# A change to a kernel

A Trainium2 kernel in Tile for eight cores. Each change is traced through the code before it is run; then its result is given, and at the end why.

## The inputs

From the reference program:

~~~python
kernel_name = 'mk_seq_preln_d1_jaxref_r8_b267dd'
~~~

The reference program's inputs, by name, type and shape, before any split over the cores:

~~~text
L0_attn_u: bfloat16 [4, 1024, 128]
L0_attn_nu_log: bfloat16 [64]
L0_attn_theta_log: bfloat16 [64]
L0_attn_gamma_log: bfloat16 [64]
L0_attn_B_re: bfloat16 [64, 128]
L0_attn_B_im: bfloat16 [64, 128]
L0_attn_C_re: bfloat16 [128, 64]
L0_attn_C_im: bfloat16 [128, 64]
L0_attn_D: bfloat16 [128, 128]
L0_ffn_ln1_w: bfloat16 [128]
L0_ffn_ln2_w: bfloat16 [128]
L0_ffn_wq: bfloat16 [128, 128]
L0_ffn_wk: bfloat16 [128, 128]
L0_ffn_wv: bfloat16 [128, 128]
L0_ffn_wo: bfloat16 [128, 128]
L0_ffn_gate_w: bfloat16 [8, 128]
L0_ffn_w1: bfloat16 [8, 256, 128]
L0_ffn_w2: bfloat16 [8, 128, 256]
L0_ffn_w3: bfloat16 [8, 256, 128]
~~~

## The kernel

This version passes the check below. Lines that stand in the diff are not repeated here, as marked.

~~~python
import math
from concourse import mybir, bass
import concourse.tile as tile
# ... lines 4 to 57 stand in the diff
        nc.sync.dma_start_transpose(out=w1T[:], in_=g("L0_ffn_w1").rearrange("e i h -> (e i) h"))
# ... lines 59 to 102 stand in the diff
        V.tensor_scalar(fq[:, 0:1], ep[:, 1:2], 1.0 / (2 * math.pi), None, ALU.mult)
        V.tensor_tensor(fq[:, 1:2], fq[:, 0:1], sgn[:, 0:1], ALU.mult)
        ph = cp.tile([128, 2, 257], F32, name="ph")
        V.tensor_scalar(ph[:, 0, :], tio[:], fq[:, 0:1], 0.25, ALU.mult, ALU.add)
        V.tensor_scalar(ph[:, 1, :], tio[:], fq[:, 1:2], None, ALU.mult)
        rn = cp.tile([128, 2, 257], F32, name="rn")
        V.tensor_scalar(rn[:], ph[:], MAGIC, -MAGIC, ALU.add, ALU.add)
# ... lines 110 to 142 stand in the diff
            V.bn_stats(st[:], src)
            V.bn_aggr(dst, st[:])
        ylast = [None]
        def quarter(k):
# ... lines 147 to 171 stand in the diff
            else:
                pi = psM.tile([128, 1], F32, name="pi", tag="m")
                T.matmul(pi[:], rot[:], ylast[0][:, 255:256], start=True, stop=True)
                ini = wp.tile([128, 1], F32, name="ini")
                V.tensor_copy(ini[:], pi[:])
# ... lines 177 to 268 stand in the diff
            ix = wp.tile([128, 8], dt.uint32, name="ix")
            V.max(mx[:], lg[:])
            V.max_index(ix[:], mx[:], lg[:])
            ixf = wp.tile([128, 2], F32, name="ixf")
            V.tensor_copy(ixf[:], ix[:, 0:2])
            dd = wp.tile([128, 1], F32, name="dd")
            V.tensor_tensor(dd[:], mx[:, 1:2], mx[:, 0:1], ALU.subtract)
            ee = wp.tile([128, 1], F32, name="ee")
            G.tensor_tensor(ee[:], ebase[:], dd[:], ALU.pow)
            rw = wp.tile([128, 2], F32, name="rw")
            V.tensor_scalar(rw[:, 0:1], ee[:], 1.0, 2.0, ALU.add, ALU.mult)
            V.reciprocal(rw[:, 0:1], rw[:, 0:1])
            V.tensor_tensor(rw[:, 1:2], rw[:, 0:1], ee[:], ALU.mult)
            g0 = wp.tile([128, 8], F32, name="g0")
# ... lines 283 to 301 stand in the diff
                for b in range(4):
# ... lines 303 to 333 stand in the diff
~~~

## The check

Each version is built for the chip and then run in the instruction-level simulator with its race detector on. The run must end, and the outputs must be finite and agree with the reference within bounds. A version can fail by a data race, a semaphore race, a deadlock, NaN or inf, wrong values, a read of memory that it has not written, or a refusal by the build. The simulator fills memory that was never written with NaN and refuses most reads of bytes that still belong to an earlier tile. Tile gives a tile its slot at its first write; tiles of one tag take their slots in the order in which the code first writes them, while other ready work may be reordered; a deadlock over slots is found when the kernel is built.

## Change 1, to the kernel above

~~~diff
--- before.py
+++ after.py
@@ -4,54 +4,55 @@
 dt = mybir.dt
 AF = mybir.ActivationFunctionType
 ALU = mybir.AluOpType
-F32, F16, BF = dt.float32, dt.float16, dt.bfloat16
-C0 = 68.0
+F32, F32R, F16, BF = dt.float32, dt.float32r, dt.float16, dt.bfloat16
 EPS = 1e-5
 MAGIC = 12582912.0
 def input_shard_spec():
     return {"L0_attn_u": (("core_a", "core_b"), None, None)}
+SCALE = 8.0 ** -0.5
+CROW = -141.5
+ZLO, ZHI = 1e-27, 1e36
 def kernel(tc, ins, outs):
     nc = tc.nc
     out = outs[0]
     g = lambda n: ins[n]
     from contextlib import ExitStack
+    X = mybir.AxisListType.X
     with ExitStack() as es:
         cp = es.enter_context(tc.sbuf_pool(name="cp", bufs=1))
         wp = es.enter_context(tc.sbuf_pool(name="wp", bufs=2))
-        ppool = es.enter_context(tc.sbuf_pool(name="pp", bufs=20))
+        ppool = es.enter_context(tc.sbuf_pool(name="pp", bufs=12))
         psS = es.enter_context(tc.psum_pool(name="psS", bufs=2))
         psM = es.enter_context(tc.psum_pool(name="psM", bufs=3))
         psO = es.enter_context(tc.psum_pool(name="psO", bufs=1))
         V, A, G, T = nc.vector, nc.scalar, nc.gpsimd, nc.tensor
         hv = V.partition_id() % 2
+        ht = T.partition_id() % 2
         ut = cp.tile([128, 8, 128], BF, name="ut")
         uv = g("L0_attn_u").rearrange("o (t p) f -> (o p) t f", p=128)
-        for k in range(4):
-            nc.sync.dma_start(out=ut[:, 2 * k:2 * k + 2, :], in_=uv[:, 2 * k:2 * k + 2, :])
-        prm = cp.tile([128, 4], BF, name="prm")
-        for i, n in enumerate(("L0_attn_nu_log", "L0_attn_theta_log", "L0_attn_gamma_log")):
-            for hf in range(2):
-                A.dma_start(out=prm[64 * hf:64 * hf + 64, i:i + 1], in_=g(n)[:].unsqueeze(1))
-        bT = cp.tile([128, 2, 128], BF, name="bT")
-        nc.sync.dma_start_transpose(out=bT[:, 0, 0:64], in_=g("L0_attn_B_re")[:])
-        nc.sync.dma_start_transpose(out=bT[:, 0, 64:128], in_=g("L0_attn_B_im")[:])
-        nc.sync.dma_start_transpose(out=bT[:, 1, 0:64], in_=g("L0_attn_B_im")[:])
-        nc.sync.dma_start_transpose(out=bT[:, 1, 64:128], in_=g("L0_attn_B_re")[:])
-        dT = cp.tile([128, 128], BF, name="dT")
-        nc.sync.dma_start_transpose(out=dT[:], in_=g("L0_attn_D")[:])
-        cst = cp.tile([128, 2, 128], BF, name="cst")
-        A.dma_start(out=cst[:, 0, 0:64], in_=g("L0_attn_C_re")[:])
-        A.dma_start(out=cst[:, 0, 64:128], in_=g("L0_attn_C_im")[:])
-        A.dma_start(out=cst[:, 1, 0:64], in_=g("L0_attn_C_im")[:])
-        A.dma_start(out=cst[:, 1, 64:128], in_=g("L0_attn_C_re")[:])
-        lnw = cp.tile([128, 2], BF, name="lnw")
-        A.dma_start(out=lnw[:, 0:1], in_=g("L0_ffn_ln1_w")[:].unsqueeze(1))
-        A.dma_start(out=lnw[:, 1:2], in_=g("L0_ffn_ln2_w")[:].unsqueeze(1))
-        gw = cp.tile([8, 128], BF, name="gw")
-        A.dma_start(out=gw[:], in_=g("L0_ffn_gate_w")[:])
-        qkv = cp.tile([128, 4, 128], BF, name="qkv")
-        for i, n in enumerate(("wk", "wq", "wv", "wo")):
-            nc.sync.dma_start_transpose(out=qkv[:, i, :], in_=g("L0_ffn_" + n)[:])
+        prow = cp.tile([16, 128], BF, name="prow")
+        brow = cp.tile([128, 128], BF, name="brow")
+        cst = cp.tile([128, 3, 64], BF, name="cst")
+        drow = cp.tile([128, 128], BF, name="drow")
+        arow = cp.tile([128, 4, 128], BF, name="arow")
+        nc.sync.dma_start(out=ut[:, 0:2, :], in_=uv[:, 0:2, :])
+        for i, n in enumerate(("nu_log", "theta_log", "gamma_log")):
+            A.dma_start(out=prow[i:i + 1, :].rearrange("p (a n) -> p a n", a=2),
+                        in_=g("L0_attn_" + n)[:].unsqueeze(0).unsqueeze(1).to_broadcast([1, 2, 64]))
+        nc.sync.dma_start(out=brow[0:64, :], in_=g("L0_attn_B_re")[:])
+        nc.sync.dma_start(out=brow[64:128, :], in_=g("L0_attn_B_im")[:])
+        G.dma_start(out=prow[3:4, :], in_=g("L0_ffn_ln1_w")[:].unsqueeze(0))
+        G.dma_start(out=prow[4:5, :], in_=g("L0_ffn_ln2_w")[:].unsqueeze(0))
+        G.dma_start(out=prow[5:13, :], in_=g("L0_ffn_gate_w")[:])
+        nc.sync.dma_start(out=arow[:, 0, :], in_=g("L0_ffn_wk")[:])
+        nc.sync.dma_start(out=arow[:, 1, :], in_=g("L0_ffn_wq")[:])
+        nc.sync.dma_start(out=ut[:, 2:8, :], in_=uv[:, 2:8, :])
+        A.dma_start(out=cst[:, 0, :], in_=g("L0_attn_C_re")[:])
+        A.dma_start(out=cst[:, 1, :], in_=g("L0_attn_C_im")[:])
+        A.dma_start(out=cst[:, 2, :], in_=g("L0_attn_C_re")[:])
+        nc.sync.dma_start(out=drow[:], in_=g("L0_attn_D")[:])
+        nc.sync.dma_start(out=arow[:, 2, :], in_=g("L0_ffn_wv")[:])
+        nc.sync.dma_start(out=arow[:, 3, :], in_=g("L0_ffn_wo")[:])
         w1T = cp.tile([128, 2048], BF, name="w1T")
         w3T = cp.tile([128, 2048], BF, name="w3T")
         w2T = cp.tile([128, 2, 1024], BF, name="w2T")
@@ -59,44 +60,45 @@
         nc.sync.dma_start_transpose(out=w3T[:], in_=g("L0_ffn_w3").rearrange("e i h -> (e i) h"))
         nc.sync.dma_start_transpose(out=w2T[:], in_=g("L0_ffn_w2").rearrange("e h i -> (e h) i"))
         idf = cp.tile([128, 128], F32, name="idf")
-        G.memset(idf[:], 0.0)
+        V.memset(idf[:], 0.0)
         G.affine_select(out=idf[:], in_=idf[:], compare_op=ALU.not_equal, fill=1.0, base=0,
                         pattern=[[-1, 128]], channel_multiplier=1)
-        swp = cp.tile([128, 128], F32, name="swp")
-        G.memset(swp[:], 0.0)
-        G.affine_select(out=swp[:], in_=swp[:], compare_op=ALU.not_equal, fill=1.0, base=64,
-                        pattern=[[-1, 128]], channel_multiplier=1)
-        G.affine_select(out=swp[:], in_=swp[:], compare_op=ALU.not_equal, fill=1.0, base=-64,
-                        pattern=[[-1, 128]], channel_multiplier=1)
-        idh = cp.tile([128, 128], F16, name="idh")
-        V.tensor_copy(idh[:], idf[:])
         idb = cp.tile([128, 128], BF, name="idb")
         V.tensor_copy(idb[:], idf[:])
         tio = cp.tile([128, 257], F32, name="tio")
         G.iota(tio[:], pattern=[[1, 257]], base=0, channel_multiplier=0, allow_small_or_imprecise_dtypes=True)
-        io8 = cp.tile([128, 8], F32, name="io8")
-        G.iota(io8[:], pattern=[[1, 8]], base=0, channel_multiplier=0, allow_small_or_imprecise_dtypes=True)
-        m16 = cp.tile([128, 4, 4], F32, name="m16")
-        G.memset(m16[:], 1.0 / math.sqrt(8.0))
-        G.affine_select(out=m16[:], in_=m16[:], compare_op=ALU.is_ge, fill=0.0, base=0,
-                        pattern=[[-32, 4], [-8, 4]], channel_multiplier=1)
-        G.affine_select(out=m16[:], in_=m16[:], compare_op=ALU.is_ge, fill=0.0, base=7,
-                        pattern=[[32, 4], [8, 4]], channel_multiplier=-1)
-        msk = cp.tile([128, 4], F32, name="msk")
-        V.tensor_reduce(msk[:], m16[:].rearrange("p i g -> p g i"), mybir.AxisListType.X, ALU.add)
-        nhalf = cp.tile([128, 8], F32, name="nhalf")
-        G.memset(nhalf[:], -0.5)
-        ebase = cp.tile([128, 1], F32, name="ebase")
-        G.memset(ebase[:], math.e)
         sgn = cp.tile([128, 2], F32, name="sgn")
         V.memset(sgn[0:64, 0:1], 1.0)
         V.memset(sgn[64:128, 0:1], -1.0)
         V.memset(sgn[0:64, 1:2], -1.0)
         V.memset(sgn[64:128, 1:2], 1.0)
-        nb = cp.tile([128, 1], F32, name="nb")
-        G.memset(nb[:], -C0)
+        wx = cp.tile([128, 2, 4, 128], F32R, name="wx")
+        G.memset(wx[:].bitcast(F32), 0.0)
+        swp = cp.tile([128, 128], F32, name="swp")
+        V.tensor_copy(swp[:].rearrange("p (a b) -> p a b", a=2)[:, 0, :], idf[:, 64:128])
+        V.tensor_copy(swp[:].rearrange("p (a b) -> p a b", a=2)[:, 1, :], idf[:, 0:64])
+        io8 = cp.tile([128, 8], F32, name="io8")
+        G.iota(io8[:], pattern=[[1, 8]], base=0, channel_multiplier=0, allow_small_or_imprecise_dtypes=True)
+        ebase = cp.tile([128, 1], F32, name="ebase")
+        G.memset(ebase[:], math.e)
+        zer = cp.tile([1, 512], BF, name="zer")
+        G.memset(zer[:], 0.0)
+        ones = cp.tile([128, 1], F32, name="ones")
+        G.memset(ones[:], 1.0)
+        V9 = cp.tile([128, 8, 16, 9], F16, name="V9")
+        G.memset(V9[:], 1.0)
+        idr = idf[:].rearrange("p (a r) -> p r a", r=32)
+        ck = cp.tile([128, 3], F32, name="ck")
+        V.tensor_reduce(ck[:, 0:1], idr[:, 16, :], X, ALU.add)
+        V.tensor_reduce(ck[:, 2:3], idr[:, 8:16, :], mybir.AxisListType.XY, ALU.add)
+        V.tensor_scalar(ck[:, 1:2], ck[:, 0:1], CROW, None, ALU.mult)
+        V.tensor_tensor(ck[:, 2:3], ck[:, 0:1], ck[:, 2:3], ALU.subtract)
+        pp = psM.tile([128, 16], BF, name="pp", tag="m")
+        T.transpose(pp[:, 0:13], prow[0:13, :], idb[0:13, 0:13])
+        pcol = cp.tile([128, 16], F32, name="pcol")
+        V.tensor_copy(pcol[:, 0:13], pp[:, 0:13])
         ep = cp.tile([128, 4], F32, name="ep")
-        A.activation(ep[:, 0:3], prm[:, 0:3], AF.Exp)
+        A.activation(ep[:, 0:3], pcol[:, 0:3], AF.Exp)
         rr = cp.tile([128, 1], F32, name="rr")
         A.activation(rr[:], ep[:, 0:1], AF.Exp, scale=-1.0)
         fq = cp.tile([128, 2], F32, name="fq")
@@ -110,33 +112,49 @@
         V.tensor_tensor(ph[:], ph[:], rn[:], ALU.subtract)
         tab = cp.tile([128, 2, 257], F32, name="tab")
         A.activation(tab[:], ph[:], AF.Sin, scale=6.2831850)
+        lnf = cp.tile([128, 2], F32, name="lnf")
+        V.tensor_scalar(lnf[:, 0:1], pcol[:, 3:4], (1.0 + EPS) ** -0.5, None, ALU.mult)
+        V.tensor_copy(lnf[:, 1:2], pcol[:, 4:5])
+        gT = cp.tile([128, 8], F32R, name="gT")
+        V.tensor_copy(gT[:], pcol[:, 5:13])
+        bT = cp.tile([128, 2, 128], F32R, name="bT")
+        pb = psM.tile([128, 128], BF, name="pb", tag="m")
+        T.transpose(pb[:], brow[:], idb[:])
+        V.tensor_copy(bT[:, 0, :], pb[:])
+        V.tensor_copy(bT[:, 1, 0:64], pb[:, 64:128])
+        V.tensor_copy(bT[:, 1, 64:128], pb[:, 0:64])
+        wc = cp.tile([128, 2, 128], F32R, name="wc")
+        gsg = cp.tile([128, 2], F32, name="gsg")
+        dT = cp.tile([128, 128], F32R, name="dT")
         rot = cp.tile([128, 128], F32, name="rot")
-        V.tensor_scalar(rot[:], swp[:], tab[:, 1, 256:257], None, ALU.mult)
-        V.scalar_tensor_tensor(rot[:], idf[:], tab[:, 0, 256:257], rot[:], ALU.mult, ALU.add)
-        wc = cp.tile([128, 2, 128], F16, name="wc")
-        gsg = cp.tile([128, 2], F32, name="gsg")
-        V.tensor_tensor(gsg[:], ep[:, 2:3].to_broadcast([128, 2]), sgn[:], ALU.mult)
-        pc = psM.tile([128, 2, 128], BF, name="pc", tag="m")
-        for i in range(2):
-            T.transpose(pc[:, i, :], cst[:, i, :], idb[:])
-        for i in range(2):
-            V.tensor_scalar(wc[:, i, :], pc[:, i, :], gsg[:, i:i + 1], None, ALU.mult)
-        lnf = cp.tile([128, 2], F32, name="lnf")
-        V.tensor_copy(lnf[:], lnw[:])
-        gT = cp.tile([128, 8], BF, name="gT")
-        pg = psM.tile([128, 8], BF, name="pg", tag="m")
-        T.transpose(pg[:], gw[:], idb[0:8, 0:8])
-        V.tensor_copy(gT[:], pg[:])
-        zT = cp.tile([128, 1024], F16, name="zT")
+        wvo = cp.tile([128, 2, 128], F32R, name="wvo")
+        def late_weights():
+            V.tensor_tensor(gsg[:], ep[:, 2:3].to_broadcast([128, 2]), sgn[:], ALU.mult)
+            pc = psM.tile([128, 2, 128], BF, name="pc", tag="m")
+            for i in range(2):
+                T.transpose(pc[:, i, :], cst[:, i:i + 2, :].rearrange("p a b -> p (a b)"), idb[:])
+            for i in range(2):
+                V.tensor_scalar(wc[:, i, :], pc[:, i, :], gsg[:, i:i + 1], None, ALU.mult)
+            pd = psM.tile([128, 128], BF, name="pd", tag="m")
+            T.transpose(pd[:], drow[:], idb[:])
+            A.copy(dT[:], pd[:])
+            for i in range(2):
+                pq_ = psM.tile([128, 128], BF, name="pq_", tag="m")
+                T.transpose(pq_[:], arow[:, i, :], idb[:])
+                for b in range(2):
+                    A.copy(wx[:, i].rearrange("p s (a r) -> p s a r", r=32)[:, :, :, 8 * b:8 * b + 8],
+                           pq_[:].rearrange("p (a s d) -> p s a d", a=4, s=4))
+            pv_ = psM.tile([128, 2, 128], BF, name="pv_", tag="m")
+            for i in range(2):
+                T.transpose(pv_[:, i, :], arow[:, 2 + i, :], idb[:])
+            A.copy(wvo[:], pv_[:])
         x1 = cp.tile([128, 8, 128], F32, name="x1")
         mv1 = cp.tile([128, 8, 2], F32, name="mv1")
         rs1 = cp.tile([128, 8], F32, name="rs1")
         mv2 = cp.tile([128, 8, 2], F32, name="mv2")
         ra2 = cp.tile([128, 2, 8], F32, name="ra2")
-        KT = cp.tile([128, 1024], F16, name="KT")
-        V9 = cp.tile([128, 8, 16, 9], F16, name="V9")
-        G.memset(V9[:], 1.0)
-        Qm = [cp.tile([128, 4, 128], F16, name=f"Qm{j}") for j in range(4)]
+        KT = cp.tile([128, 4, 1024], F16, name="KT")
+        Qx = [cp.tile([128, 4, 128], F16, name=f"Qx{j}") for j in range(4)]
         wown = [cp.tile([128, 128], F32, name=f"wown{j}") for j in range(4)]
         def stats(dst, src, tag):
             st = wp.tile([128, 6], F32, name="st", tag=tag)
@@ -147,25 +165,28 @@
             q2 = slice(2 * k, 2 * k + 2)
             for t in (2 * k, 2 * k + 1):
                 stats(mv1[:, t, :], ut[:, t, :], "st1")
-            ve = wp.tile([128, 2], F32, name="ve")
-            G.tensor_scalar(ve[:], mv1[:, q2, 1], EPS, None, ALU.add)
-            G.tensor_tensor(rs1[:, q2], ve[:], nhalf[:, 0:2], ALU.pow)
-            z = wp.tile([128, 2, 128], F16, name="z")
+            G.tensor_scalar(rs1[:, q2], mv1[:, q2, 1], EPS, -0.5, ALU.add, ALU.pow)
+            z = wp.tile([128, 2, 128], F32, name="z")
             for s in range(2):
                 t = 2 * k + s
                 V.tensor_scalar(z[:, s, :], ut[:, t, :], mv1[:, t, 0:1], rs1[:, t:t + 1], ALU.subtract, ALU.mult)
-            pz = psM.tile([128, 256], F16, name="pz", tag="m")
-            for s in range(2):
-                T.transpose(pz[:, s * 128:s * 128 + 128], z[:, s, :], idh[:])
-            zk = zT[:, 256 * k:256 * k + 256]
-            A.copy(zk, pz[:])
-            pv = psS.tile([128, 2, 256], F32, name="pv", tag="S")
-            for i in range(2):
-                T.matmul(pv[:, i, :], bT[:, i, :], zk, start=True, stop=True)
+            pz = psM.tile([128, 256], F32, name="pz", tag="m")
+            for s in range(2):
+                T.transpose(pz[:, s * 128:s * 128 + 128], z[:, s, :], idf[:])
+            zk = wp.tile([128, 256], F32R, name="zk")
+            if k == 0:
+                A.copy(zk[:], pz[:])
+            else:
+                V.tensor_copy(zk[:], pz[:])
+            pv = psM.tile([128, 2, 256], F32, name="pv", tag="m")
+            for i in range(2):
+                T.matmul(pv[:, i, :], bT[:, i, :], zk[:], start=True, stop=True)
+            if k == 0:
+                late_weights()
             mm = wp.tile([128, 2, 256], F32, name="mm")
             V.tensor_tensor(mm[:], pv[:], tab[:, :, 0:256], ALU.mult)
             ms = wp.tile([128, 256], F32, name="ms")
-            V.tensor_tensor(ms[:], mm[:, 0, :], mm[:, 1, :], ALU.add)
+            (V if k == 0 else G).tensor_tensor(ms[:], mm[:, 0, :], mm[:, 1, :], ALU.add)
             y = wp.tile([128, 256], F32, name="y")
             if k == 0:
                 init = 0.0
@@ -177,92 +198,119 @@
                 init = ini[:]
             V.tensor_tensor_scan(y[:], rr[:].to_broadcast([128, 256]), ms[:], init, ALU.mult, ALU.add)
             ylast[0] = y
-            xx = wp.tile([128, 2, 256], F16, name="xx")
+            xx = wp.tile([128, 2, 256], F32R, name="xx")
             V.tensor_tensor(xx[:], tab[:, :, 0:256], y[:].unsqueeze(1).to_broadcast([128, 2, 256]), ALU.mult)
             po = psM.tile([128, 2, 128], F32, name="po", tag="m")
             for s in range(2):
                 c = slice(128 * s, 128 * s + 128)
-                T.matmul(po[:, s, :], xx[:, 0, c], wc[:, 0, :], start=True, stop=False)
-                T.matmul(po[:, s, :], xx[:, 1, c], wc[:, 1, :], start=False, stop=False)
-                T.matmul(po[:, s, :], zT[:, 256 * k + 128 * s:256 * k + 128 * s + 128], dT[:], start=False, stop=True)
+                T.matmul(po[:, s, :], zk[:, c], dT[:], start=True, stop=False)
+                T.matmul(po[:, s, :], xx[:, 0, c], wc[:, 0, :], start=False, stop=False)
+                T.matmul(po[:, s, :], xx[:, 1, c], wc[:, 1, :], start=False, stop=True)
             V.tensor_tensor(x1[:, q2, :], po[:], ut[:, q2, :], ALU.add)
             for t in (2 * k, 2 * k + 1):
                 stats(mv2[:, t, :], x1[:, t, :], "st2")
-            vb = wp.tile([128, 2, 2], F32, name="vb")
-            G.tensor_scalar(vb[:, 0, :], mv2[:, q2, 1], EPS, None, ALU.add)
-            G.tensor_scalar(vb[:, 1, :], mv2[:, q2, 1], 1.0 + EPS, EPS * EPS, ALU.mult, ALU.add)
-            G.tensor_tensor(ra2[:, :, q2], vb[:], nhalf[:, 0:4].rearrange("p (a b) -> p a b", a=2), ALU.pow)
-            wn = wp.tile([128, 2, 128], F16, name="wn")
+            G.tensor_scalar(ra2[:, 1, q2], mv2[:, q2, 1], EPS * EPS / (1.0 + EPS), -0.5, ALU.add, ALU.pow)
+            wn = wp.tile([128, 2, 128], F32, name="wn")
             for s in range(2):
                 t = 2 * k + s
                 V.tensor_scalar(wn[:, s, :], x1[:, t, :], mv2[:, t, 0:1], ra2[:, 1, t:t + 1], ALU.subtract, ALU.mult)
-            pw = psM.tile([128, 256], F16, name="pw", tag="m")
-            for s in range(2):
-                T.transpose(pw[:, s * 128:s * 128 + 128], wn[:, s, :], idh[:])
-            wT = wp.tile([128, 256], F16, name="wT")
+            pw = psM.tile([128, 256], F32, name="pw", tag="m")
+            for s in range(2):
+                T.transpose(pw[:, s * 128:s * 128 + 128], wn[:, s, :], idf[:])
+            wT = wp.tile([128, 256], F32R, name="wT")
             V.tensor_scalar(wT[:], pw[:], lnf[:, 0:1], None, ALU.mult)
-            pkq = psM.tile([128, 2, 256], F32, name="pkq", tag="m")
-            T.matmul(pkq[:, 0, :], qkv[:, 0, :], wT[:], start=True, stop=True)
-            T.matmul(pkq[:, 1, :], qkv[:, 1, :], wT[:], start=True, stop=True)
+            pq = psM.tile([128, 4, 128], F32, name="pq", tag="m")
+            for s in range(4):
+                T.matmul(pq[:, s, :], wx[:, 1, s, :], wT[:, bass.ds(ht * 128, 128)], start=True, stop=True)
+            hq = wp.tile([128, 4, 128], F16, name="hq")
+            V.tensor_scalar(hq[:], pq[:], ck[:, 1:2], None, ALU.add)
+            V.scalar_tensor_tensor(Qx[k][:], hq[:], ck[:, 2:3], pq[:], ALU.mult, ALU.add)
+            for i in range(2):
+                pk = psM.tile([128, 2, 256], F32, name="pk", tag="m")
+                for s in range(2):
+                    T.matmul(pk[:, s, :], wx[:, 0, 2 * i + s, :], wT[:], start=True, stop=True)
+                V.tensor_scalar(KT[:, 2 * i:2 * i + 2, 256 * k:256 * k + 256], pk[:], ck[:, 0:1], None, ALU.add)
             pvv = psM.tile([128, 2, 128], F32, name="pvv", tag="m")
             for s in range(2):
-                T.matmul(pvv[:, s, :], wT[:, s * 128:s * 128 + 128], qkv[:, 2, :], start=True, stop=True)
-            V.tensor_copy(KT[:, 256 * k:256 * k + 256], pkq[:, 0, :])
-            V.tensor_tensor(Qm[k][:],
-                            pkq[:, 1, bass.ds(hv * 128, 128)].unsqueeze(1).to_broadcast([128, 4, 128]),
-                            msk[:].unsqueeze(2).to_broadcast([128, 4, 128]), ALU.mult)
+                T.matmul(pvv[:, s, :], wT[:, s * 128:s * 128 + 128], wvo[:, 0, :], start=True, stop=True)
             V.tensor_copy(V9[:, q2, :, 0:8], pvv[:].rearrange("p s (h d) -> p s h d", d=8))
+            if k == 0:
+                V.tensor_scalar(rot[:], swp[:], tab[:, 1, 256:257], None, ALU.mult)
+                V.scalar_tensor_tensor(rot[:], idf[:], tab[:, 0, 256:257], rot[:], ALU.mult, ALU.add)
+            G.tensor_scalar(ra2[:, 0, q2], mv2[:, q2, 1], EPS, -0.5, ALU.add, ALU.pow)
             V.tensor_scalar(wown[k][:], x1[:, bass.ds(hv + 2 * k, 1), :].rearrange("p a f -> p (a f)"),
                             mv2[:, bass.ds(hv + 2 * k, 1), 0], ra2[:, 0, bass.ds(hv + 2 * k, 1)],
                             ALU.subtract, ALU.mult)
         O = {}
-        def attn(j, kt):
-            if kt == 0:
-                O[j] = psO.tile([128, 16, 9], F32, name="O", tag="O")
-            for u in range(2):
-                S = psS.tile([128, 1024], F32, name="S", tag="S")
+        cnt = [0] * 4
+        lag = []
+        def open_o(js):
+            Ob = psO.tile([128, 3, 16, 9], F32, name="Ob", tag="O")
+            n = len(js) * 144
+            T.matmul(Ob[:].rearrange("p c h d -> p (c h d)")[:, 0:n], zer[:, 0:128], zer[:, 0:n],
+                     start=True, stop=True, skip_group_check=True)
+            for i, j in enumerate(js):
+                O[j] = Ob[:, i]
+        def unit(j, kt, u):
+            S = psS.tile([128, 2, 4, 128], F32, name="S", tag="S")
+            for s in range(4):
                 for ii in range(2):
-                    i = 2 * u + ii
-                    T.matmul(S[:, ii * 512:ii * 512 + 512], KT[32 * i:32 * i + 32, kt * 128:kt * 128 + 128],
-                             Qm[j][32 * i:32 * i + 32].rearrange("p g q -> p (g q)"),
-                             start=True, stop=True, tile_position=(32 * i, 0))
-                P = ppool.tile([128, 8, 128], BF, name="P")
-                A.activation(P[:].rearrange("p a q -> p (a q)"), S[:], AF.Exp, bias=nb[:])
-                for ii in range(2):
-                    for gg in range(4):
-                        hd = 4 * (2 * u + ii) + gg
-                        T.matmul(O[j][:, hd, :], P[:, ii * 4 + gg, :], V9[:, kt, hd, :],
-                                 start=(kt == 0 and hd == 0), stop=(kt == 7 and hd == 15), skip_group_check=True)
-        every = [cp.tile([128, 8, 128], BF, name=f"every{j}") for j in range(4)]
-        res = [cp.tile([128, 128], BF, name=f"res{j}") for j in range(4)]
-        def post(j, cc):
+                    a = 2 * u + ii
+                    T.matmul(S[:, ii, s, :], KT[32 * a:32 * a + 32, s, kt * 128:kt * 128 + 128],
+                             Qx[j][32 * a:32 * a + 32, s, :], start=True, stop=True, tile_position=(32 * a, 0))
+            P = ppool.tile([128, 8, 128], BF, name="P")
+            A.activation(P[:], S[:].rearrange("p i s q -> p (i s) q"), AF.Exp, scale=SCALE)
+            lag.append((j, kt, u, P))
+            while len(lag) > 2:
+                flush()
+        def flush():
+            j, kt, u, P = lag.pop(0)
+            cnt[j] += 1
+            for x in range(8):
+                hd = 8 * u + x
+                T.matmul(O[j][:, hd, :], P[:, x, :], V9[:, kt, hd, :],
+                         start=False, stop=(cnt[j] == 16), skip_group_check=True)
+        resA = cp.tile([128, 3, 128], BF, name="resA")
+        resB = cp.tile([128, 128], BF, name="resB")
+        evA = cp.tile([128, 8, 3, 128], BF, name="evA")
+        evB = cp.tile([128, 8, 128], BF, name="evB")
+        zall = cp.tile([128, 4, 16], F32, name="zall")
+        on = [cp.tile([128, 16, 8], F32, name=f"on{j}") for j in range(4)]
+        def evac(j):
+            V.tensor_copy(zall[:, j, :], O[j][:, :, 8])
             rz = wp.tile([128, 16], F32, name="rz")
-            V.reciprocal(rz[:], O[j][:, :, 8])
-            on = wp.tile([128, 16, 8], F16, name="on")
-            V.tensor_tensor(on[:], O[j][:, :, 0:8], rz[:].unsqueeze(2).to_broadcast([128, 16, 8]), ALU.mult)
-            pt = psM.tile([128, 128], F16, name="pt", tag="m")
-            T.transpose(pt[:], on[:].rearrange("p h d -> p (h d)"), idh[:])
-            oT = wp.tile([128, 128], F16, name="oT")
+            V.reciprocal(rz[:], zall[:, j, :])
+            V.tensor_tensor(on[j][:], O[j][:, :, 0:8], rz[:].unsqueeze(2).to_broadcast([128, 16, 8]), ALU.mult)
+        def post(j):
+            pt = psM.tile([128, 128], F32, name="pt", tag="m")
+            T.transpose(pt[:], on[j][:].rearrange("p h d -> p (h d)"), idf[:])
+            oT = wp.tile([128, 128], F32R, name="oT")
             V.tensor_copy(oT[:], pt[:])
             pa = psM.tile([128, 128], F32, name="pa", tag="m")
-            T.matmul(pa[:], oT[:], qkv[:, 3, :], start=True, stop=True)
+            T.matmul(pa[:], oT[:], wvo[:, 1, :], start=True, stop=True)
             h = wp.tile([128, 128], F32, name="h")
             V.tensor_tensor(h[:], pa[:], wown[j][:], ALU.add)
+            yield
             mh = wp.tile([128, 2], F32, name="mh")
             stats(mh[:], h[:], "st3")
             mq = wp.tile([128, 1], F32, name="mq")
             V.scalar_tensor_tensor(mq[:], mh[:, 0:1], mh[:, 0:1], mh[:, 1:2], ALU.mult, ALU.add)
-            G.tensor_scalar(mq[:], mq[:], EPS, None, ALU.add)
             rh = wp.tile([128, 1], F32, name="rh")
-            G.tensor_tensor(rh[:], mq[:], nhalf[:, 0:1], ALU.pow)
-            hn = wp.tile([128, 128], F16, name="hn")
+            G.tensor_scalar(rh[:], mq[:], EPS, -0.5, ALU.add, ALU.pow)
+            hn = wp.tile([128, 128], F32, name="hn")
             V.tensor_scalar(hn[:], h[:], rh[:], None, ALU.mult)
-            ph_ = psM.tile([128, 128], F16, name="ph_", tag="m")
-            T.transpose(ph_[:], hn[:], idh[:])
+            yield
+            ph_ = psM.tile([128, 128], F32, name="ph_", tag="m")
+            T.transpose(ph_[:], hn[:], idf[:])
+            hTr = wp.tile([128, 128], F32R, name="hTr")
+            V.tensor_scalar(hTr[:], ph_[:], lnf[:, 1:2], None, ALU.mult)
             hT = wp.tile([128, 128], F16, name="hT")
-            V.tensor_scalar(hT[:], ph_[:], lnf[:, 1:2], None, ALU.mult)
+            G.tensor_copy(hT[:], hTr[:].bitcast(F32))
+            acc = wp.tile([128, 128], F32, name="acc")
+            V.tensor_tensor(acc[:], h[:], x1[:, bass.ds(hv + 2 * j, 1), :].rearrange("p a f -> p (a f)"), ALU.add)
+            yield
             pl = psM.tile([128, 8], F32, name="pl", tag="m")
-            T.matmul(pl[:], hT[:], gT[:], start=True, stop=True)
+            T.matmul(pl[:], hTr[:], gT[:], start=True, stop=True)
             lg = wp.tile([128, 8], F32, name="lg")
             V.tensor_copy(lg[:], pl[:])
             mx = wp.tile([128, 8], F32, name="mx")
@@ -283,19 +331,10 @@
             V.tensor_scalar(g0[:], io8[:], ixf[:, 0:1], rw[:, 0:1], ALU.is_equal, ALU.mult)
             g1 = wp.tile([128, 8], F32, name="g1")
             V.tensor_scalar(g1[:], io8[:], ixf[:, 1:2], rw[:, 1:2], ALU.is_equal, ALU.mult)
-            gt = wp.tile([128, 8], F16, name="gt")
+            gt = wp.tile([128, 8], F32, name="gt")
             V.tensor_tensor(gt[:], g0[:], g1[:], ALU.add)
-            xe = wp.tile([128, 8, 128], F16, name="xe")
-            for hf in range(2):
-                pb = psM.tile([128, 4, 128], F32, name="pb", tag="m")
-                for e in range(4):
-                    T.matmul(pb[:, e, :], gt[:, hf * 4 + e:hf * 4 + e + 1].to_broadcast([128, 128]), idh[:],
-                             start=True, stop=True)
-                V.tensor_tensor(xe[:, hf * 4:hf * 4 + 4, :], pb[:],
-                                hT[:].unsqueeze(1).to_broadcast([128, 4, 128]), ALU.mult)
-            base = wp.tile([128, 128], F32, name="base")
-            V.tensor_tensor(base[:], h[:], x1[:, bass.ds(hv + 2 * j, 1), :].rearrange("p a f -> p (a f)"), ALU.add)
-            Y = psM.tile([128, 128], F32, name="Y", tag="m")
+            yield
+            dst = resA[:, j, :] if j < 3 else resB[:]
             for pr in range(4):
                 h1 = psM.tile([128, 4, 128], F32, name="h1", tag="m")
                 h3 = psM.tile([128, 4, 128], F32, name="h3", tag="m")
@@ -303,31 +342,131 @@
                     e, hf = 2 * pr + b // 2, b % 2
                     ws = slice(e * 256 + hf * 128, e * 256 + hf * 128 + 128)
                     T.matmul(h1[:, b, :], w1T[:, ws], hT[:], start=True, stop=True)
-                    T.matmul(h3[:, b, :], w3T[:, ws], xe[:, e, :], start=True, stop=True)
+                for b in range(4):
+                    e, hf = 2 * pr + b // 2, b % 2
+                    ws = slice(e * 256 + hf * 128, e * 256 + hf * 128 + 128)
+                    T.matmul(h3[:, b, :], w3T[:, ws], hT[:], start=True, stop=True)
                 th = wp.tile([128, 4, 128], F16, name="th")
                 A.activation(th[:], h1[:], AF.Tanh, scale=0.5)
                 aa = wp.tile([128, 4, 128], F32, name="aa")
                 V.scalar_tensor_tensor(aa[:], th[:], 1.0, h1[:], ALU.add, ALU.mult)
                 hb = wp.tile([128, 4, 128], BF, name="hb")
                 V.tensor_tensor(hb[:], aa[:], h3[:], ALU.mult)
+                Y = psM.tile([128, 2, 128], F32, name="Y", tag="m")
                 for b in range(4):
                     e, hf = 2 * pr + b // 2, b % 2
-                    T.matmul(Y[:], hb[:, b, :], w2T[:, hf, e * 128:e * 128 + 128],
-                             start=(pr == 0 and b == 0), stop=(pr == 3 and b == 3))
-            V.tensor_tensor(res[j][:], Y[:], base[:], ALU.add)
-            cc.remote_dma_broadcast_einops(every[j][:], res[j][:], remote_sem=cc.sems[j], repeat="R p f -> S p R f")
-            cc.wait_inc(cc.sems[j], 16, acquire=[every[j][:]])
-            ov = out.rearrange("b (j h p) c -> j p b h c", j=4, h=2)[j]
-            ev = every[j][:].rearrange("p (b h) c -> p b h c", h=2)
+                    T.matmul(Y[:, b // 2, :], hb[:, b, :], w2T[:, hf, e * 128:e * 128 + 128],
+                             start=(hf == 0), stop=(hf == 1))
+                for b in range(2):
+                    e = 2 * pr + b
+                    V.scalar_tensor_tensor(dst if e == 7 else acc[:], Y[:, b, :], gt[:, e:e + 1], acc[:],
+                                           ALU.mult, ALU.add)
+                yield
+        def run(gen):
+            for _ in gen:
+                pass
+        def safe_attention(j):
+            for hd in range(16):
+                a, s = hd // 4, hd % 4
+                r = slice(32 * a, 32 * a + 32)
+                S = psS.tile([128, 1024], F32, name="Sx", tag="S")
+                for c in range(2):
+                    T.matmul(S[:, 512 * c:512 * c + 512], Qx[j][r, s, :], KT[r, s, 512 * c:512 * c + 512],
+                             start=True, stop=True, tile_position=(32 * a, 0))
+                nm = wp.tile([128, 1], F32, name="nm")
+                V.tensor_reduce(nm[:], S[:], X, ALU.max)
+                V.tensor_scalar(nm[:], nm[:], -SCALE, None, ALU.mult)
+                Px = ppool.tile([128, 8, 128], BF, name="Px", tag="P")
+                A.activation(Px[:].rearrange("p a k -> p (a k)"), S[:], AF.Exp, bias=nm[:], scale=SCALE)
+                pX = psM.tile([128, 8, 128], BF, name="pX", tag="m")
+                for kt in range(8):
+                    T.transpose(pX[:, kt, :], Px[:, kt, :], idb[:])
+                Pt = ppool.tile([128, 8, 128], BF, name="Pt", tag="P")
+                V.tensor_copy(Pt[:], pX[:])
+                px = psM.tile([128, 9], F32, name="px", tag="m")
+                for kt in range(8):
+                    T.matmul(px[:], Pt[:, kt, :], V9[:, kt, hd, :], start=(kt == 0), stop=(kt == 7))
+                rx = wp.tile([128, 1], F32, name="rx")
+                V.reciprocal(rx[:], px[:, 8:9])
+                V.tensor_scalar(on[j][:, hd, :], px[:, 0:8], rx[:], None, ALU.mult)
+        quarter(0)
+        open_o([0, 1, 2])
+        quarter(1)
+        for kt in (0, 1):
+            for u in range(2):
+                unit(0, kt, u)
+        quarter(2)
+        for kt in range(4):
+            for j in (0, 1):
+                if not (j == 0 and kt < 2):
+                    for u in range(2):
+                        unit(j, kt, u)
+        quarter(3)
+        for j in (0, 1):
+            for kt in (4, 5):
+                for u in range(2):
+                    unit(j, kt, u)
+        gens = []
+        def drive(j, kts, steps):
+            n = 0
+            for kt in kts:
+                for u in range(2):
+                    unit(j, kt, u)
+                    n += 1
+                    if gens and n % steps == 0:
+                        try:
+                            next(gens[0])
+                        except StopIteration:
+                            gens.pop(0)
+        drive(0, (6, 7), 99)
+        drive(1, (6, ), 99)
+        evac(0)
+        gens.append(post(0))
+        drive(1, (7, ), 1)
+        drive(2, (0,), 1)
+        evac(1)
+        gens.append(post(1))
+        drive(2, range(1, 8), 1)
+        while len(lag):
+            flush()
+        evac(2)
+        while gens:
+            run(gens.pop(0))
+        open_o([3])
+        gens.append(post(2))
+        drive(3, range(8), 2)
+        while len(lag):
+            flush()
+        while gens:
+            run(gens.pop(0))
+        evac(3)
+        gd = cp.tile([128, 64], F32, name="gd")
+        zf = zall[:].rearrange("p a b -> p (a b)")
+        gs = cp.tile([128, 1], F32, name="gs")
+        V.tensor_scalar(gd[:], zf, ZLO, None, ALU.is_ge)
+        V.scalar_tensor_tensor(gd[:], zf, ZHI, gd[:], ALU.is_le, ALU.mult)
+        V.tensor_reduce(gs[:], gd[:], X, ALU.add)
+        pg = psM.tile([1, 1], F32, name="pg", tag="m")
+        T.matmul(pg[:], gs[:], ones[:], start=True, stop=True)
+        flag = cp.tile([1, 1], dt.int32, name="flag")
+        V.tensor_scalar(flag[:], pg[:], 64.0 * 128 - 0.5, None, ALU.is_lt)
+        fv = nc.values_load(flag[0:1, 0:1], min_val=0, max_val=1)
+        with tc.If(fv > 0):
+            for j in range(4):
+                safe_attention(j)
+                if j < 3:
+                    run(post(j))
+        with tc.collective(replica_groups=[list(range(8))], shared_outs=[evA[:], evB[:]], sems=2) as cc:
+            cc.remote_dma_broadcast_einops(evA[:].rearrange("p r j c -> p r (j c)"), resA[:].rearrange("p j c -> p (j c)"),
+                                           remote_sem=cc.sems[0], repeat="R p f -> S p R f")
+            run(post(3))
+            cc.remote_dma_broadcast_einops(evB[:], resB[:], remote_sem=cc.sems[1], repeat="R p f -> S p R f")
+            cc.wait_inc(cc.sems[0], 16, acquire=[evA[:]])
+            ov = out.rearrange("b (j h p) c -> b h p j c", j=4, h=2)
+            for r in range(8):
+                nc.sync.dma_start(out=ov[r // 2, r % 2, :, 0:3], in_=evA[:, r])
+            cc.wait_inc(cc.sems[1], 16, acquire=[evB[:]])
+            ow = out.rearrange("b (j h p) c -> j p b h c", j=4, h=2)[3]
+            ev = evB[:].rearrange("p (b h) c -> p b h c", h=2)
             for b in range(4):
-                nc.sync.dma_start(out=ov[:, b], in_=ev[:, b])
-        done = set()
-        for k in range(4):
-            quarter(k)
-            for j in range(k + 1):
-                pass
-        with tc.collective(replica_groups=[list(range(8))], shared_outs=[e[:] for e in every], sems=4) as cc:
-            for j in range(4):
-                for kt in range(8):
-                    attn(j, kt)
-                post(j, cc)
+                nc.sync.dma_start(out=ow[:, b], in_=ev[:, b])
~~~

### Trace

1. Hunks in order.
- Constants and loads: F32R, SCALE, CROW and the z bounds appear. C0 goes. `pp` drops to 12 bufs. `prow`, `brow`, `cst`, `drow`, `arow` are loaded plainly in place of most transposing loads.
- Constant tiles: `wx`, `swp`, `zer`, `ones`, `ck`, `pcol` appear. `nhalf`, `msk`, `m16`, `nb`, `idh` go.
- Weights: transposed on TensorE, many inside `late_weights()`, through tag `m`.
- `quarter`: F32R operands, padded `KT` [128,4,1024] and `Qx`. `pv` moves from psS to psM.
- Attention: `open_o`, `unit`, `flush`, one `Ob` bank for three j.
- `post`: a generator, gate applied after w2.
- End: guard, `tc.If`, two broadcasts with two semaphores.

2. PSUM space. Tag `S` holds [128,2,4,128] F32 = 4096 B, two banks, times 2 = 4 banks. Tag `m`: the largest are `pv`, `pk`, `pq`, `h1`, `h3` at 2048 B and `pX` at 8*128*2 = 2048 B, one bank times 3. `Ob` is 3*16*9*4 = 1728 B, one bank. The total is 8 of 8. SBUF: `P` falls by 16 KiB, `KT` grows by 6 KiB, `wx` adds 4 KiB. Growth is small.

3. Does every parameter reach its new column? `prow[0:3]` hold nu, theta and gamma, each 64 values repeated twice; rows 3, 4 hold ln1, ln2; rows 5..12 the gate. `T.transpose(pp[:, 0:13], prow[0:13, :], idb[0:13, 0:13])` reads only written rows. Thirteen 2-byte elements is odd, and the PSUM page of the Trainium skill says an odd count zeroes the half-word after the last. That half-word is `pp[:, 13]`, which nobody reads. `pcol[:, 3:4]`, `[4:5]`, `[5:13]` match the rows.

4. `brow` transposed gives B_re in columns 0..63 and B_im in 64..127; `bT[:,1]` swaps the halves as before. `cst[:, i:i+2]` gives re,im then im,re. `swp[:, 0:64]` = `idf[:, 64:128]` puts a one at p = j+64, and the other half at p = j-64, the same matrix as the removed affine selects. `rot` is written at the end of `quarter(0)` and first read in `quarter(1)`.

5. Can `late_weights()` starve tag `m`? In quarter 0 `pv` is written and not read until `mm`, after the call. Then `pc`, `pd`, `pq_`, `pq_`, `pv_` pass through the other two slots, each with its reader right after it. `pz` is released by the `zk` copy, which precedes the `pv` matmul. No tile needs the slot of `pv` before `mm`; in order of first writes, `pc` and `pd` take the other two, `pq_` would be next. If slots rotate strictly, `pq_` waits for `pv`, whose reader `mm` waits only on the `pv` matmuls and `tab`. On VectorE `mm` stands behind the `wc` writes, which of the tiles of tag `m` need only `pc`. On ScalarE the copies behind `pq_` do not gate `mm`. No cycle under either rule.

6. Padding of heads. `pq_` column is a*32+s*8+d; the copy puts it at `wx[:, i, s, 32a+8b+d]` for b = 0, 1. The memset supplied zeros for r = 16..31. `ck[:,0]` is 1 at r = 16; `ck[:,2]` is +1 at r = 16 and -1 at r = 8..15. Key rows: k, k, 1, 0. Query: `hq` = F16(pq), at row 16 -141.5, exact in F16. `Qx` = pq at r 0..7, rounded to F16, equal to `hq`; pq-hq at 8..15; -141.5 at 16. The score is q·k - 141.5, and times 8^-0.5 it is q·k/√8 - 50.03. A constant offset cancels in the normalisation.

7. Row tiles in one bank? The PSUM page of the Trainium skill says two row tiles writing one bank collide. `S[:, ii, s, :]`: bank is ii, and row tile a = 2u+ii is fixed within a bank for one unit. For u = 0 banks get tiles 0 and 1; the next use of a slot follows the Exp read. In `safe_attention` one head uses one a for both banks, and the reads by `tensor_reduce` and Exp stand before the reuse. Clean.

8. Accumulation in `Ob`. The zero matmul with `start=True` covers n = 432 columns (144 for j = 3), clears the bank, sets those bits and writes zeros. Every later matmul has `start=False`, so j = 0, 1, 2 interleave without a second clear. Row tiles are full-height here. VectorE's `evac(0)` reads the bank while TensorE still adds to j = 1; same tensor, same bank, which Tile orders.

9. Is each j complete before `evac`? For j = 0: kt 0,1 after quarter 1, kt 2,3 after quarter 2, 4,5 after quarter 3, 6,7 in `drive`: 16 units. `drive(1,(6,))` adds two, so `lag` holds only j = 1 when `evac(0)` stands. For j = 1: 8+4+2+2 = 16, and `drive(2,(0,))` pushes it out. j = 2 and 3 are flushed explicitly. The keys for kt 4,5 come from quarter 2, written earlier. `open_o([3])` takes the single psO slot after `evac(2)`; all three j have been read.

10. Generators. Only `gens[0]` advances, so two `post` bodies never interleave and the two-slot tags `h`, `acc`, `gt`, `hT` stay unshared. No PSUM tile crosses a `yield`: `pa` ends in `h`, `ph_` in `hTr`, `pl` in `lg`, `h1` in `aa`, `h3` in `hb`, `Y` in the final adds. `Y` halves are closed groups; the second `start` clears bits, not data.

11. Arithmetic of `post`: gating after w2 equals gating h3, since the product is linear in h3. e = 7 writes `dst` once, reading `acc`. For norm 2, (v+ε²/(1+ε))^-0.5 times (1+ε)^-0.5 in `lnf` equals the removed form ((1+ε)v+ε²)^-0.5.

12. Operands. GpSimd touches SBUF only: `ms`, `hT`, the pow ops. Each VectorE op has at most one PSUM tensor (`Qx`: hq in SBUF, pq in PSUM). F32R matmuls pair F32R with F32R: `bT`/`zk`, `wx`/`wT`, `wT`/`wvo`, `wvo`/`oT`, `hTr`/`gT`, `zk`/`dT`, `xx`/`wc`. Is the bitcast memset of `wx` enough for a builder check on F32R producers? The Trainium skill does not say; zero is exact in any rounding. The TensorE dynamic slice uses `ht` from TensorE's own id.

13. Guard. `zall` has 64 columns; the sum over partitions is 8192 when all pass, compared with 8191.5. `safe_attention` rewrites `on[j]`; `post(0..2)` rewrite `resA`, and `post(3)` stands outside. So both branches leave all inputs of the broadcasts written.

14. Collective. `resA` goes out as [128,384] into `evA` rows per rank; `resB` follows after `post(3)`. Each send has its own semaphore and wait of 16, the constant of the old sends to eight ranks, then the reads of `evA` and `evB`. `ov[r // 2, r % 2, :, 0:3]` is [128,3,128], as `evA[:, r]`. Rank r maps to b = r//2, h = r%2, like the old `(b h)`.

15. Weighing. No fault was found. The riskiest new access is the shared `Ob` bank, closed by the single zeroing `T.matmul(Ob...)` with `start=True` and `start=False` everywhere after. What remains uncertain is builder rules on F32R and the `tc.If` region. The forecast is a pass.

Verdict before the run: it passes the check (chance of passing: 76 in 100).

### Result

The version was refused by the build.

~~~text
AssertionError: tensor_scalar on nc.gpsimd: op0=add and op1=pow must each be one of bypass, add, subtract, mult, max, min, is_equal, is_gt, is_ge, is_le, is_lt, the Pool engine's TENSOR_SCALAR op set (neuron-cc: NCC_IXCG966 "Instruction engine check failed (Pool)"; a bit-vector op pair is a Vector-engine-only form there, NCC_IBIR766). not_equal and the bit-vector ops run on nc.vector.tensor_scalar; divide, pow, mod and abs_max on neither engine's tensor_scalar
~~~

## Trying a fix

The build refuses a `tensor_scalar` on `nc.gpsimd` with op0=add and op1=pow, because `pow` is outside the Pool engine's TENSOR_SCALAR set. The message adds that `pow` exists on neither engine's `tensor_scalar`, so moving the call to VectorE would not help. The change removed `nhalf` and fused each add and power into one call. The first offender is `G.tensor_scalar(rs1[:, q2], mv1[:, q2, 1], EPS, -0.5, ALU.add, ALU.pow)`. The same pair stands in the calls writing `ra2[:, 1, q2]`, `ra2[:, 0, q2]` and `rh`. A repair can supply the exponent -0.5 as a tensor and take the power with `G.tensor_tensor`, the form the passing kernel used and `ee` still uses. All four places need it; the adds keep their constants.

~~~diff
--- before.py
+++ after.py
@@ -82,4 +82,6 @@
         ebase = cp.tile([128, 1], F32, name="ebase")
         G.memset(ebase[:], math.e)
+        nhalf = cp.tile([128, 2], F32, name="nhalf")
+        G.memset(nhalf[:], -0.5)
         zer = cp.tile([1, 512], BF, name="zer")
         G.memset(zer[:], 0.0)
@@ -166,5 +168,6 @@
             for t in (2 * k, 2 * k + 1):
                 stats(mv1[:, t, :], ut[:, t, :], "st1")
-            G.tensor_scalar(rs1[:, q2], mv1[:, q2, 1], EPS, -0.5, ALU.add, ALU.pow)
+            G.tensor_scalar(rs1[:, q2], mv1[:, q2, 1], EPS, None, ALU.add)
+            G.tensor_tensor(rs1[:, q2], rs1[:, q2], nhalf[:], ALU.pow)
             z = wp.tile([128, 2, 128], F32, name="z")
             for s in range(2):
@@ -210,5 +213,6 @@
             for t in (2 * k, 2 * k + 1):
                 stats(mv2[:, t, :], x1[:, t, :], "st2")
-            G.tensor_scalar(ra2[:, 1, q2], mv2[:, q2, 1], EPS * EPS / (1.0 + EPS), -0.5, ALU.add, ALU.pow)
+            G.tensor_scalar(ra2[:, 1, q2], mv2[:, q2, 1], EPS * EPS / (1.0 + EPS), None, ALU.add)
+            G.tensor_tensor(ra2[:, 1, q2], ra2[:, 1, q2], nhalf[:], ALU.pow)
             wn = wp.tile([128, 2, 128], F32, name="wn")
             for s in range(2):
@@ -238,5 +242,6 @@
                 V.tensor_scalar(rot[:], swp[:], tab[:, 1, 256:257], None, ALU.mult)
                 V.scalar_tensor_tensor(rot[:], idf[:], tab[:, 0, 256:257], rot[:], ALU.mult, ALU.add)
-            G.tensor_scalar(ra2[:, 0, q2], mv2[:, q2, 1], EPS, -0.5, ALU.add, ALU.pow)
+            G.tensor_scalar(ra2[:, 0, q2], mv2[:, q2, 1], EPS, None, ALU.add)
+            G.tensor_tensor(ra2[:, 0, q2], ra2[:, 0, q2], nhalf[:], ALU.pow)
             V.tensor_scalar(wown[k][:], x1[:, bass.ds(hv + 2 * k, 1), :].rearrange("p a f -> p (a f)"),
                             mv2[:, bass.ds(hv + 2 * k, 1), 0], ra2[:, 0, bass.ds(hv + 2 * k, 1)],
@@ -297,5 +302,6 @@
             V.scalar_tensor_tensor(mq[:], mh[:, 0:1], mh[:, 0:1], mh[:, 1:2], ALU.mult, ALU.add)
             rh = wp.tile([128, 1], F32, name="rh")
-            G.tensor_scalar(rh[:], mq[:], EPS, -0.5, ALU.add, ALU.pow)
+            G.tensor_scalar(rh[:], mq[:], EPS, None, ALU.add)
+            G.tensor_tensor(rh[:], rh[:], nhalf[:, 0:1], ALU.pow)
             hn = wp.tile([128, 128], F32, name="hn")
             V.tensor_scalar(hn[:], h[:], rh[:], None, ALU.mult)
~~~

Each `tensor_scalar` on GpSimd now carries only `add`, and each power uses the `tensor_tensor` form that the passing kernel already built. The values are the same, each output is rewritten in place over identical columns, and `nhalf` adds 8 bytes per partition. The remaining risk is a fault hidden by this early refusal: the F32R operands, the `tc.If` region or the memory total. Those weigh more than the patch itself. Chance of passing: 66 in 100.

The patched version passed the check.

The run confirms that the four split calls pass the whole check, with the F32R operands and the `tc.If` region kept; nothing was run on a chip. The patch cures the fault for the check and gives up only the fusing of add and power. It adds no other order and leaves no such pair. The forecast's "`nhalf` adds 8 bytes per partition" counts data; padded, the tile takes 32.

## Why change 1 failed

The rule that decides the case comes from the message: each operation of a Pool `tensor_scalar` must lie in that instruction's own set, whatever the other operation is, and membership in another instruction's set does not count.

Before the change the two steps stood apart: `G.tensor_scalar(ve[:], mv1[:, q2, 1], EPS, None, ALU.add)`, then `G.tensor_tensor` with `nhalf`. That split protected the lines, and it went with the constant tile.

On a chip. The build refuses this version, so no program exists and nothing reaches a chip.

The trace in hindsight. Step 12 went wrong. It wrote "GpSimd touches SBUF only: `ms`, `hT`, the pow ops", which checks the memory of those operands and never asks whether the power is a legal op of GpSimd `tensor_scalar`. Step 1 listed `nhalf` as gone without asking what had needed it. Step 1 also wrote that `swp` appears, but the version before had that tile; Change 1 only builds it from `idf` in place of the affine selects. Step 8's "Row tiles are full-height here" holds for the matmuls on `P`, not for the opening zero matmul, whose `zer` operands have one partition. Neither slip bears on the refusal.

The printed diff gave the warning. Every removed `pow` stood in a `G.tensor_tensor` with an `nhalf` tile, and the untouched `G.tensor_tensor(ee[:], ebase[:], dd[:], ALU.pow)` has the same form. A deleted constant tile and four new fused pairs of one kind called for the op set of that instruction on that engine.

Steps 12 and 15 left F32R as uncertain, and step 15 the `tc.If` region; the patched version keeps both. The counts in steps 2, 6, 9 and 13 hold on recount, though step 2's list of SBUF growth was not complete.

To carry over. When a change puts an op into a `tensor_scalar`, alone or fused with another, check each op against that instruction's set on the engine that runs it, apart from the operands' memory; `pow` accepted in `tensor_tensor` is no evidence for `tensor_scalar`.
